# A change to a kernel

A Trainium2 kernel in Tile. Each change is traced through the code before it is run; then its result is given, and at the end why.

## The kernel

This version passes the check below. Parts that the changes do not touch are left out, as marked.

~~~python
from contextlib import ExitStack
import concourse.bass as bass
import concourse.tile as tile
from concourse import mybir
from concourse._compat import with_exitstack
F32 = mybir.dt.float32
I32 = mybir.dt.int32
AF = mybir.ActivationFunctionType
ALU = mybir.AluOpType
AX = mybir.AxisListType
P = 128
NEG = -9000000000000000.0
@with_exitstack
def gat_kernel(
    ctx: ExitStack,
    tc: tile.TileContext,
    xT,
    xn,
    xkvT,
    qT,
    adj,
    wsT,
# ... lines 23 to 33 left out
):
    nc = tc.nc
    B, F, N = xT.shape
    NG, L = adj.shape[3], adj.shape[4]
    H, DH = 16, 32
    C = F // P
    HL = P // DH
    NT = N // P
    BM = B * NG
    S = 2 * NG
    W = H * S
    ND = NG - 1
    WD = H * 2 * ND
    R = P // HL
    HN = (N - NG) // 2
    SCALE = float(1.0 / DH**0.5)
    PSUM = bass.MemoryType.PSUM
    DRAM = bass.MemoryType.DRAM
    const = ctx.enter_context(tc.tile_pool(name="const", bufs=1))
    dram = ctx.enter_context(tc.tile_pool(name="dram", bufs=1, space=DRAM))
    load = ctx.enter_context(tc.tile_pool(name="load", bufs=2))
    sfp = ctx.enter_context(tc.tile_pool(name="sfp", bufs=3))
    msk = ctx.enter_context(tc.tile_pool(name="msk", bufs=2))
    ps_s = ctx.enter_context(tc.tile_pool(name="ps_s", bufs=2, space=PSUM))
    acc = {}
    def bank(name, at=None):
        tag = {} if at is None else {"bufs": 1}
        return acc["pool"].tile([P, 512], F32, tag="acc" if at is None else f"acc{at}", name=name, **tag)
    ctx.enter_context(tc.manual_schedule())
    ws_v = const.tile([P, C, F], F32, name="ws_v")
    ws_s = const.tile([P, 4, 2, F // 2], F32, name="ws_s")
    qw = const.tile([P, C, B], F32, name="qw")
    bo = const.tile([P, C], F32, name="bo")
    wb_sb = const.tile([P, L], F32, name="wb_sb")
    bb_sb = const.tile([P, 1], F32, name="bb_sb")
    kvn = const.tile([P, C, BM], F32, name="kvn")
    g0 = const.tile([P, C, WD], F32, name="g0")
    zero = const.tile([P, HL * 2 * DH], F32, name="zero")
    cq_d = dram.tile([B, H, 2, NG], F32, name="cq_d")
    vw_d = dram.tile([2, C, BM, P], F32, name="vw_d")
    bd_d = dram.tile([C, B, 32, HL, 2, DH], F32, name="bd_d")
    g_d = dram.tile([C * C, P, B - 2, WD // C], F32, name="g_d")
    g1_d = dram.tile([C * C, P, WD // C], F32, name="g1_d")
    nz_d = dram.tile([B, N], F32, name="nz_d")
    xs, xns, rss, adjs, nzs, sfs, cqs, gs, vds = {}, {}, {}, {}, {}, {}, {}, {}, {}
    adds, fulls, wts, outs, held, sf_ps, conds, prods = {}, {}, {}, [], [None] * 3, {}, {}, {}
    sums, parts, us, done = {}, {}, {}, {}
    def behind(one, other):
        if other is not None:
            info = mybir.DependencyInfo(mybir.DependencyClass.Sync, mybir.DependencyReason.DATA)
            tc.add_manual_dep(one.ins, other.ins.name, info, reason="loads in turn")
    def load_x(b, ks=range(C), ins=None):
        if ks[0] == 0:
            xs[b] = load.tile([P, C, N], F32, tag="x", name=f"x{b}", bufs=3)
        at = slice(ks[0], ks[-1] + 1)
        behind(nc.sync.dma_start(xs[b][:, at], xT[b].rearrange("(c p) n -> p c n", p=P)[:, at]), ins)
    def load_xn(b, h, ins=None):
        t = xns[b, h] = load.tile([P, 2, F], F32, tag="xn", name=f"xn{b}_{h}")
        behind(nc.sync.dma_start(t, xn[b].rearrange("(p j) f -> p j f", j=4)[:, 2 * h : 2 * h + 2]), ins)
    def load_adj(b, h, ins=None):
        t = adjs[b, h] = load.tile([P, 2, S * L], I32, tag="adj", name=f"adj{b}_{h}", bufs=3)
        a = adj[b, h * 2 * P : (h + 1) * 2 * P].rearrange("(t p) d m l -> p t (d m l)", p=P)
        behind(nc.sync.dma_start(t, a), ins)
    def load_cq(b):
        cqs[b] = load.tile([P, HL, S], F32, tag="cq", name=f"cq{b}")
        for a in range(HL):
            nc.sync.dma_start(
                cqs[b][bass.ts(a, R)].rearrange("p h m -> p (h m)"),
                cq_d[b : b + 1, bass.ts(a, HL)].rearrange("b h d m -> b (h d m)").partition_broadcast(R),
            )
    def load_keys(b, ks=range(C), ins=None):
        if ks[0] == 0:
            gs[b] = gp.tile([P, C, WD], F32, tag="g", name=f"g{b}")
        src = g1_d if b == 1 else g_d[:, :, b - 2]
        at = slice(C * ks[0], C * (ks[-1] + 1))
        to = gs[b].rearrange("p c (a w) -> p (c a) w", a=C)[:, at]
        behind(nc.sync.dma_start(to, src.rearrange("x p w -> p x w")[:, at]), ins)
    def load_values(b):
        vds[b] = gp.tile([P, HL, 2, DH], F32, tag="vd", name=f"vd{b}", bufs=1)
        for c in range(C):
            nc.sync.dma_start(
                vds[b][bass.ts(c, 32)].rearrange("p e i g -> p (e i g)"), bd_d[c, b].rearrange("r e i g -> r (e i g)")
            )
    def clear_blocks(zero):
        nc.sync.dma_start(
            bd_d.rearrange("c b r e i g -> (c b r) (e i g)").rearrange("(n p) w -> p n w", p=P),
            zero.unsqueeze(1).to_broadcast([P, C * B * 32 // P, HL * 2 * DH]),
        )
    def blocks():
        bb = bd_d.rearrange("c b r e i g -> (c b) r e i g")
        vv = vw_d.rearrange("d c (b m) (e g) -> d (c b) m e g", m=NG, e=HL)
        for e in range(HL):
            for i in range(2):
                j = (e * S) // 32 + i
                for d in range(2):
                    lo = max(e * S + d * NG, 32 * j)
                    hi = min(e * S + (d + 1) * NG, 32 * j + 32)
                    if lo < hi:
                        m, r = lo - e * S - d * NG, lo - 32 * j
                        nc.sync.dma_start(bb[:, r : r + hi - lo, e, i], vv[d, :, m : m + hi - lo, e])
    def row_sum(b, j):
        if j == 0:
            rss[b] = msk.tile([P, 4], F32, tag="rs", name=f"rs{b}")
        t = xns[b, j // 2]
        nc.scalar.activation(t[:, j % 2], t[:, j % 2], AF.Identity, accum_out=rss[b][:, j : j + 1])
    def row_mask(b, queue=nc.sync):
        t = msk.tile([P, 4], F32, tag="nz4", name=f"nz4_{b}")
        nc.gpsimd.tensor_scalar(t, rss[b], 0.0, 0.0, ALU.is_equal, ALU.is_equal)
        queue.dma_start(nz_d[b].rearrange("(p j) -> p j", j=4), t)
    def load_nz(b, ins=None):
        nzs[b] = load.tile([P, N], F32, tag="nz", name=f"nz{b}")
        behind(nc.sync.dma_start(nzs[b], nz_d[b : b + 1].partition_broadcast(P)), ins)
    def row_sums(b):
        t = rss[b] = load.tile([P, 2, F], F32, tag="xn", name=f"rx{b}")[:, 0]
        nc.gpsimd.tensor_add(t, xs[b][:, 0], xs[b][:, 1])
        for k in range(2, C):
            nc.gpsimd.tensor_add(t, t, xs[b][:, k])
    def row_flags(b):
        ps = bank(f"ps_nz{b}")
        nc.tensor.matmul(ps[:, :N], ones, rss[b], start=True, stop=True)
        nzs[b] = load.tile([P, N], F32, tag="nz", name=f"nz{b}")
        nc.vector.tensor_scalar(nzs[b], ps[:, :N], 0.0, None, ALU.not_equal)
    def self_feat(b, f, h, parts=((0, range(C)), (1, range(C)))):
        lo, hi = max(NG, h * N // 2), (h + 1) * N // 2
        for i, ks in parts:
            if (i, ks[0]) == (0, 0):
                if (f, h) == (0, 0):
                    new_self(b)
                held[0] = bank(f"ps_sf{b}_{f}{h}", 3 if (f, h) == (1, 1) else None)
            for k in ks:
                for a in range(HL):
                    nc.tensor.matmul(
                        held[0][bass.ts(a, R), i * N // 2 : i * N // 2 + hi - lo],
                        ws_v[:, k, bass.ds((2 * f + i) * P + a * R, R)], xs[b][:, k, lo:hi],
                        start=(k == 0), stop=(k == C - 1),
                    )
            if (i, ks[-1]) == (1, C - 1):
                sf_ps[b, f, h] = held[0]
    def self_copy(b, f, h):
        lo, hi = max(NG, h * N // 2), (h + 1) * N // 2
        ps = sf_ps.pop((b, f, h))
        for i in range(2):
            nc.vector.scalar_tensor_tensor(
                sfs[b][:, 2 * f + i, lo:hi], nzs[b][:, lo:hi], qw[:, 2 * f + i, b : b + 1],
                ps[:, i * N // 2 : i * N // 2 + hi - lo], ALU.mult, ALU.add,
            )
    def weight_sums():
        (a11, a12), (a21, a22) = [[ws_v[:, 2 * j : 2 * j + 2, bass.ts(i, F // 2)] for j in range(2)] for i in range(2)]
        s1, s2, s3, s4 = (ws_s[:, i] for i in range(4))
        nc.gpsimd.tensor_add(s1, a21, a22)
        nc.gpsimd.tensor_sub(s2, s1, a11)
        nc.gpsimd.tensor_sub(s3, a11, a21)
        nc.gpsimd.tensor_sub(s4, a12, s2)
    def half(l):
        return slice(NG + l * HN, NG + (l + 1) * HN)
    def x_block(b, j, l):
        return xs[b][:, 2 * j : 2 * j + 2, half(l)]
    def x_sum(b, n):
        t = sums[b, n] = xsum.tile([P, 2, HN], F32, tag=f"t{n}", name=f"t{b}_{n}")
        one, two = {
            1: lambda: (x_block(b, 0, 1), x_block(b, 0, 0)),
            2: lambda: (x_block(b, 1, 1), sums[b, 1]),
            3: lambda: (x_block(b, 1, 1), x_block(b, 0, 1)),
            4: lambda: (x_block(b, 1, 0), sums[b, 2]),
        }[n]()
        nc.gpsimd.tensor_sub(t, one, two)
    def product(b, n):
        w, x = {
            1: ((0, 0), lambda: x_block(b, 0, 0)),
            2: ((0, 1), lambda: x_block(b, 1, 0)),
            3: (3, lambda: x_block(b, 1, 1)),
            4: ((1, 1), lambda: sums[b, 4]),
            5: (0, lambda: sums[b, 1]),
            6: (1, lambda: sums[b, 2]),
            7: (2, lambda: sums[b, 3]),
        }[n]
        x = x()
        if n == 1:
            parts[b, "a"] = [bank(f"ps_a{b}_{i}", i) for i in range(2)]
        if n == 2:
            parts[b, "d"] = bank(f"ps_d{b}", 2)
        if n == 5:
            parts[b, "c"] = bank(f"ps_c{b}", 3)
        for i in range(2):
            for k in range(2):
                for a in range(HL):
                    at = i * P + a * R
                    if isinstance(w, tuple):
                        lhs = ws_v[:, 2 * w[1] + k, bass.ds(w[0] * F // 2 + at, R)]
                    else:
                        lhs = ws_s[:, w, k, bass.ds(at, R)]
                    if n in (2, 3, 5):
                        to = parts[b, "d" if n == 2 else "c"][bass.ts(a, R), bass.ts(i, HN)]
                        start = k == 0 if n == 2 else (n, i, k) == (5, 0, 0)
                        stop = k == 1 if n == 2 else (n, i, k) == (3, 1, 1)
                    else:
                        to = parts[b, "a"][i][bass.ts(a, R), :HN]
                        start, stop = (n, k) == (1, 0), (n, k) == (4, 1)
                    nc.tensor.matmul(to, lhs, x[:, k], start=start, stop=stop, skip_group_check=n != 2)
    def partial(b, n, f, l, to=None):
        if to is None:
            to = us[b, n] = xsum.tile([P, 2, HN], F32, tag=f"u{n}", name=f"u{b}_{n}")
        for i in range(2):
            done["partial"] = nc.vector.scalar_tensor_tensor(
                to[:, i], nzs[b][:, half(l)], qw[:, 2 * f + i, b : b + 1], parts[b, "a"][i][:, :HN],
                ALU.mult, ALU.add,
            )
    def block(b, f, l):
        return sfs[b][:, 2 * f : 2 * f + 2, half(l)]
    def joined(b, n, key, f, l):
        nc.vector.tensor_add(
            block(b, f, l), parts[b, key][:, : 2 * HN].rearrange("p (i n) -> p i n", i=2), us.pop((b, n))
        )
    def new_self(b):
        sfs[b] = sfp.tile([P, C, N], F32, tag="sf", name=f"sf{b}")
        nc.scalar.copy(sfs[b][:, :, :NG], kvn[:, :, bass.ts(b, NG)])
    def mask_mul(b, h):
        a = adjs[b, h].rearrange("p t (m l) -> p (t m) l", l=L)
        p = prods[b, h] = (msk if h == 0 or b == 0 else xsum).tile(
            [P, 2 * S, L + 1], F32, tag="prod", name=f"prod{b}_{h}", bufs=1
        )
        if b == 0:
            nc.scalar.copy(p[:, :, :L], a)
            nc.gpsimd.tensor_mul(p[:, :, :L], p[:, :, :L], wb_sb.unsqueeze(1).to_broadcast([P, 2 * S, L]))
        else:
            for l in range(L):
                nc.scalar.activation(p[:, :, l], a[:, :, l], AF.Identity, scale=wb_sb[:, l : l + 1])
    def mask_count(b, h):
        a = adjs[b, h]
        cond = msk.tile([P, 2 * S], F32, tag="cond", name=f"cond{b}_{h}")
        nc.vector.tensor_reduce(cond, a.rearrange("p t (m l) -> p (t m) l", l=L), AX.X, ALU.add)
        nc.gpsimd.tensor_scalar(prods[b, h][:, :, L], cond, 0.0, NEG, ALU.is_le, ALU.mult)
    def mask_sum(b, h):
        add = conds[b, h] = msk.tile([P, 2 * S], F32, tag="add", name=f"add{b}_{h}")
        done["masks"] = nc.vector.tensor_reduce(add, prods.pop((b, h)), AX.X, ALU.add)
        adds[b, h] = msk.tile([P, 2, HL, S], F32, tag="both", name=f"both{b}_{h}")
    def mask_spread(b, h, quarters=range(4)):
        add = conds[b, h]
        for a in quarters:
            for g in range(HL):
                r = bass.ts(g, R)
                nc.scalar.copy(adds[b, h][bass.ts(a, R), :, g], add[r].rearrange("p (t m) -> p t m", t=2))
    def full_add(b, nt):
        f = fulls[b, nt] = msk.tile([P, H * S], F32, tag="full", name=f"full{b}_{nt}").rearrange(
            "p (g h m) -> p g h m", g=HL, m=S
        )
        shape = [P, HL, HL, S]
        nc.gpsimd.tensor_add(
            f, cqs[b].unsqueeze(1).to_broadcast(shape),
            adds[b, nt // 2][:, nt % 2].unsqueeze(2).to_broadcast(shape),
        )
    def scores(b, nt, g, bank, ks=range(C)):
        keys = gs[b].rearrange("p c (a w) -> p c a w", a=HL)
        whole = len(ks) == C
        for j in range(2):
            for k in ks:
                for a in range(HL):
                    nc.tensor.matmul(
                        bank[bass.ts(a, R), bass.ts(j, WD // HL)],
                        sfs[b][:, k, bass.ds(nt * P + (2 * g + j) * R, R)], keys[:, k, a],
                        start=(k == 0 and (whole or j == 0)), stop=(k == C - 1 and (whole or j == 1)),
                    )
    def softmax_view(f):
        return f.rearrange("p (a g) h (d m) -> p a (g h d) m", a=2, m=NG)
    full = [P, 2, H, NG]
    def weigh(b, nt, ps, between=None):
        f = softmax_view(fulls.pop((b, nt)))
        nc.vector.tensor_add(
            f[:, :, :, 1:], ps[:, :, : WD // 2].rearrange("p g (h m) -> p g h m", m=ND), f[:, :, :, 1:]
        )
        mx = ps[:, 0, WD // 2 : WD // 2 + 2 * H].rearrange("p (g h) -> p g h", g=2)
        nc.vector.tensor_reduce(mx, f, AX.X, ALU.max)
        if between is not None:
            between()
        s = soft.tile(full, F32, tag="s", name=f"s{b}_{nt}", bufs=3)
        nc.vector.tensor_sub(s, f, mx.unsqueeze(3).to_broadcast(full))
        return s
    def expo(s):
        sw = s.rearrange("p a h m -> p (a h m)")
        done["exp"] = nc.scalar.activation(sw, sw, AF.Exp)
    def weigh_half(b, nt, bank, s, a):
        f = softmax_view(fulls[b, nt])[:, a]
        nc.vector.tensor_add(
            f[:, :, 1:], bank[:, : WD // 2].rearrange("p (h m) -> p h m", m=ND), f[:, :, 1:]
        )
        mx = bank[:, WD // 2 : WD // 2 + H]
        nc.vector.tensor_reduce(mx, f, AX.X, ALU.max)
        nc.vector.tensor_sub(s[:, a], f, mx.unsqueeze(2).to_broadcast([P, H, NG]))
        nc.scalar.activation(s[:, a], s[:, a], AF.Exp)
    def normal_half(b, nt, s, a, engine):
        sm = soft.tile([P, H], F32, tag="smh", name=f"sm{b}_{nt}{a}")
        nc.vector.tensor_reduce(sm, s[:, a], AX.X, ALU.add)
        nc.vector.reciprocal(sm, sm)
        engine.tensor_mul(s[:, a], s[:, a], sm.unsqueeze(2).to_broadcast([P, H, NG]))
    def turn_half(b, nt, s, a):
        nc.vector.transpose(
            wts[b][:, nt, bass.ts(a, W // 2)], s[:, a].rearrange("p h m -> p (h m)")
        )
    def normal(b, nt, s):
        sm = soft.tile([P, 2, H], F32, tag="sm", name=f"sm{b}_{nt}")
        nc.vector.tensor_reduce(sm, s, AX.X, ALU.add)
        nc.vector.reciprocal(sm, sm)
        done["normal"] = nc.gpsimd.tensor_mul(s, s, sm.unsqueeze(3).to_broadcast(full))
    def turn(b, nt, s):
        if nt == 0:
            wts[b] = work.tile([P, NT, W], F32, tag="wt", name=f"wt{b}")
        nc.vector.transpose(wts[b][:, nt], s.rearrange("p a h m -> p (a h m)"))
    def attend(b, banks, tiles=slice(0, NT), start=True, stop=True):
        wt = wts[b][:, tiles].rearrange("p t (g w) -> p (t g) w", g=HL)
        for i in range(2):
            for e in range(HL):
                j = e * S // 32 + i
                for a in range(HL):
                    r = bass.ts(a, R)
                    nc.tensor.matmul(
                        banks[a][bass.ts(e, DH)].rearrange("p (t n) -> p t n", n=32),
                        vds[b][r, e, i], wt[r, :, bass.ts(j, 32)],
                        start=start and i == 0, stop=stop and i == 1,
                    )
    def finish(b, o, banks):
        for c in range(C):
            add = nc.vector.tensor_add(o[:, c], banks[c], sfs[b][:, c])
            if c == 0:
                done["add"] = add
        for c in range(C):
            relu = nc.scalar.activation(o[:, c], o[:, c], AF.Relu, bias=bo[:, c : c + 1])
            if c == 0:
                done["relu"] = relu
    def residual(b, c, o):
        nc.gpsimd.tensor_add(o[:, c], o[:, c], xs[b][:, c])
        outs.append((b, c, o))
    def store():
        for b, c, o in outs:
            nc.sync.dma_start(out[b, bass.ts(c, P)], o[:, c])
        outs.clear()
    with tc.tile_pool(name="setup", bufs=1) as sp, tc.tile_pool(name="ps_acc", bufs=4, space=PSUM) as acc["pool"]:
        wq_sb = sp.tile([P, 2, C, F], F32, name="wq_sb")
        wo_sb = sp.tile([P, 2, C, F], F32, name="wo_sb")
        khD = sp.tile([P, 2 * C, B * ND], F32, name="khD")
        kvT = sp.tile([P, C, BM], F32, name="kvT")
        q_sb = sp.tile([P, C, B], F32, name="q_sb")
        sel = sp.tile([P, B], F32, name="sel")
        bs_sb = sp.tile([P, C], F32, name="bs_sb")
        bk_sb = sp.tile([P, 2, C], F32, name="bk_sb")
        bq_sb = sp.tile([P, 2, C], F32, name="bq_sb")
        bo_sb = sp.tile([P, 2, C], F32, name="bo_sb")
        bqw = sp.tile([P, 2, C], F32, name="bqw")
        bqbd = sp.tile([P, 2, C, DH], F32, name="bqbd")
        ones = sp.tile([P, P], F32, name="ones")
        br_sb = sp.tile([P, F], F32, name="br_sb")
        ws_q = load.tile([P, C, F], F32, tag="x", name="ws_q", bufs=3)
        wk_sb = [sfp.tile([P, C, F], F32, tag="sf", name=f"wk{d}") for d in range(2)]
        with tc.tile_pool(name="setup_k", bufs=1) as sk:
            xkv = sk.tile([P, C, BM], F32, name="xkv")
            nzk = sk.tile([P, BM], F32, name="nzk")
            rsk = sk.tile([P, BM], F32, name="rsk")
            nc.vector.memset(ones, 1.0)
            ps_q = ps_s.tile([P, 2, 512], F32, tag="s", name="ps_q4")
# ... lines 392 to 403 left out
            def rows(sb, src, queue=nc.sync):
                queue.dma_start(sb, src.rearrange("(c p) f -> p c f", p=P))
            def kv_rows(k, queue=nc.sync):
                rows(xkv[:, k : k + 1], xkvT[bass.ts(k, P)])
                rows(ws_v[:, k : k + 1], wsT[bass.ts(k, P)], queue)
# ... lines 409 to 435 left out
            def kv_terms(fc, k):
                for a in range(HL):
                    nc.tensor.matmul(
                        kv_ps[fc][bass.ts(a, R), :BM], ws_v[:, k, bass.ds(fc * P + a * R, R)], xkv[:, k],
                        start=(k == 0), stop=(k == C - 1),
                    )
# ... lines 442 to 448 left out
            q4 = sk.tile([P, F], F32, name="q4")
# ... lines 450 to 454 left out
            ps = ps_s.tile([P, 2, 512], F32, tag="s", name="ps_q")
# ... lines 456 to 466 left out
            for fc in range(C):
                qp = sk.tile([P, B, NG], F32, tag="qp", name=f"qp{fc}", bufs=4)
# ... lines 469 to 478 left out
            def key_rows(d, jc):
# ... lines 480 to 487 left out
                kh0 = msk.tile([P, B], F32, tag="kh0", name=f"kh0{d}{jc}", bufs=4)
# ... lines 489 to 494 left out
            def bias_terms(d, c):
                t = msk.tile([P, H * S], F32, tag="full", name=f"bqt{d}{c}")[:, :F]
                nc.vector.scalar_tensor_tensor(
                    t, wq_sb[:, d, c], 1.0, br_sb, ALU.mult, ALU.mult, accum_out=bqw[:, d, c : c + 1],
                )
            def biases():
                nc.vector.tensor_add(bqw, bqw, bq_sb)
                for hl in range(HL):
                    nc.vector.tensor_scalar(
                        bqbd[bass.ts(hl, DH), :, :, hl], bqw[bass.ts(hl, DH)], SCALE, None, ALU.mult
                    )
                nc.vector.tensor_add(bo, bo_sb[:, 0], bo_sb[:, 1])
                nc.vector.tensor_add(bo, bo, bs_sb)
        with tc.tile_pool(name="setup_g", bufs=4) as sg:
            def bias_scores(d):
# ... lines 510 to 515 left out
                if d == 0:
                    stages["c"] = load.tile([P, 2, F], F32, tag="xn", name="c")
# ... lines 518 to 529 left out
            def values(t, ds, k):
# ... lines 531 to 540 left out
                if k == C - 1:
                    v = msk.tile([P, H * S], F32, tag="full", name=f"v{t}{ds[0]}")[:, :F]
# ... lines 543 to 549 left out
            HB = B // 2
            def keys(runs):
                pairs = [ps_s.tile([P, 2, 512], F32, tag="s", name=f"ps_g{runs[0]}{i}") for i in range(2)]
# ... lines 553 to 563 left out
                for fc, hg, d, lo, hi in runs:
                    n = (hi - lo) * HB * ND
                    if (fc, hg) not in stages:
                        stages[fc, hg] = sg.tile([P, B, HL, 2, ND], F32, tag="st", name=f"st{fc}{hg}")
# ... lines 568 to 584 left out
            def self_step(b, f, h, i, k):
                self_feat(b, f, h, ((i, (k,)),))
                if (i, k) == (1, C - 1):
                    self_copy(b, f, h)
# ... lines 589 to 610 left out
            rest = [(d, hg) for hg in range(C) for d in range(2)]
            first = None
            for n, runs in enumerate(bursts):
                for i in range(len(rest)):
                    if i < (4 if n == 0 else 1) or any(fc == 0 and (d, hg) == rest[0] for fc, hg, d, _, _ in runs):
                        key_rows(*rest.pop(0))
                keys(runs)
                if rest:
                    for d in range(2):
                        bias_terms(d, n)
                    continue
                first = n if first is None else first
                for kind in plan[n - first] if n - first < len(plan) else ():
                    f, args = steps[kind].pop(0)
                    f(*args)
# ... lines 626 to 633 left out
                    row_sums(1)
                if n == 13:
                    weight_sums()
                if 10 < n < 15:
                    mask_spread(0, 0, (n - 11,))
                if n == 15:
                    mask_mul(0, 1)
# ... lines 641 to 644 left out
    acc["pool"] = ctx.enter_context(tc.tile_pool(name="ps_loop", bufs=1, space=PSUM))
    soft = ctx.enter_context(tc.tile_pool(name="soft", bufs=2))
    gp = ctx.enter_context(tc.tile_pool(name="gp", bufs=2))
    work = ctx.enter_context(tc.tile_pool(name="work", bufs=2))
    xsum = ctx.enter_context(tc.tile_pool(name="xsum", bufs=1))
    ident = ctx.enter_context(tc.tile_pool(name="one", bufs=1)).tile([P, P], F32, name="ident")
    gs[0] = g0
    with tc.manual_schedule():
        load_keys(1)
        def put_self(banks, lo, hi, q):
            nc.tensor.matmul(
                banks[q][:, : (hi - lo) * P], ident, biased[:, q, lo * P : hi * P], start=True, stop=False
            )
        prev = None
        o = None
        banks = None
        for b in range(B):
            more = b + 1 < B
            if b == 1:
                nc.gpsimd.memset(ident, 0.0)
                nc.gpsimd.affine_select(
                    out=ident, in_=ident, pattern=[[-1, P]], compare_op=ALU.not_equal, fill=1.0,
                    base=0, channel_multiplier=1,
                )
            for nt in range(NT):
                last = not more
                final = last and nt == NT - 1
                store()
                if b == 0 and nt == 1:
                    load_adj(1, 0)
                    load_cq(1)
# ... lines 676 to 678 left out
                    load_xn(2, 1)
                if b == 0 and nt == 2:
                    blocks()
                if nt == 2 and last or nt == 3 and b == 0:
                    load_values(b)
                if final:
                    ps = [bank(f"ps_s{b}_{nt}{g}", g) for g in range(2)]
                else:
                    pair = ps_s.tile([P, 2, 512], F32, tag="s", name=f"ps_s{b}_{nt}")
                    ps = [pair[:, g] for g in range(2)]
                s = None
                if nt == 0:
                    if b == 0:
                        for g in range(2):
                            scores(b, nt, g, ps[g])
                        mask_sum(b, 1)
                    else:
                        mask_mul(b, 1)
                        product(b, 4)
                        for g in range(2):
                            scores(b, nt, g, ps[g], range(2))
                        normal(*prev)
                        partial(b, 4, 1, 0, block(b, 1, 0))
                        if more:
                            load_x(b + 1, range(2), done["exp"])
                            load_x(b + 1, range(2, C), done["partial"])
                        for g in range(2):
                            scores(b, nt, g, ps[g], range(2, C))
                        if more:
                            row_mask(b + 1)
# ... lines 709 to 711 left out
                        mask_sum(b, 1)
                        if more:
                            load_adj(b + 1, 0, done["masks"])
                    mask_spread(b, 1, (0, 1))
                    if last:
                        biased = work.tile([P, C, N], F32, tag="o", name="biased")
                        for c in (2, 3):
                            nc.scalar.activation(biased[:, c], sfs[b][:, c], AF.Identity, bias=bo[:, c : c + 1])
                    s = weigh(b, nt, pair)
                    expo(s)
                    mask_spread(b, 1, (2, 3))
                    if prev is not None:
                        turn(*prev)
                    full_add(b, 1)
                    if more:
                        x_sum(b + 1, 1)
                    else:
                        for c in (2, 3):
                            nc.gpsimd.tensor_add(biased[:, c, N - P :], biased[:, c, N - P :], xs[b][:, c, N - P :])
                if nt == 1:
                    if b > 0:
                        joined(b, 2, "c", 0, 1)
                    if b > 0 and more:
                        load_nz(b + 1, done["exp"])
                        load_cq(b + 1)
                    normal(*prev)
                    if b > 0 and more:
                        load_adj(b + 1, 1, done["normal"])
                    if b == 0:
                        self_feat(0, 1, 1)
                    for g in range(2):
                        scores(b, nt, g, ps[g])
                    if b == 0:
                        self_copy(0, 1, 1)
                    if last:
                        for c in (0, 1):
                            nc.scalar.activation(biased[:, c], sfs[b][:, c], AF.Identity, bias=bo[:, c : c + 1])
                    s = weigh(b, nt, pair)
                    expo(s)
# ... lines 751 to 755 left out
                    if last:
                        for c in (0, 1):
                            nc.gpsimd.tensor_add(biased[:, c], biased[:, c], xs[b][:, c])
                if nt == 2:
                    if more:
                        mask_mul(b + 1, 0)
                    else:
                        full_add(b, NT - 1)
                    if b > 0:
                        banks = [bank(f"ps_o{b - 1}_{q}", q) for q in range(4)]
                        attend(b - 1, banks)
                        o = work.tile([P, C, N], F32, tag="o", name=f"o{b - 1}")
                        finish(b - 1, o, banks)
                        if b + 2 < B:
                            load_xn(b + 2, 0, done["add"])
                            load_xn(b + 2, 1, done["relu"])
                    normal(*prev)
                    for g in range(2):
                        scores(b, nt, g, ps[g])
                    if more:
                        product(b + 1, 1)
                        product(b + 1, 2)
                    s = weigh(b, nt, pair, (lambda: partial(b + 1, 1, 0, 0)) if more else None)
                    expo(s)
                    turn(*prev)
                    if b > 0 and more:
                        load_keys(b + 1, range(2), done["exp"])
                    if more:
                        full_add(b, NT - 1)
                    if b > 0:
                        for c in (0, 1):
                            residual(b - 1, c, o)
                if nt == 3 and more:
                    mask_count(b + 1, 0)
                    product(b + 1, 6)
# ... lines 791 to 799 left out
                    if b > 0:
                        load_keys(b + 1, range(2, C), done["masks"])
                    mask_spread(b + 1, 0)
                    for g in range(2):
# ... lines 804 to 815 left out
                if final:
                    normal(*prev)
                    o_last = gp.tile([P, C, WD], F32, tag="g", name=f"o{b}")[:, :, :N]
                    pair = ps_s.tile([P, 2, 512], F32, tag="s", name=f"ps_o{b}_0")
                    most = [pair[:, q] for q in range(2)]
                    most += [bank(f"ps_o{b}_{q}", q) for q in (2, 3)]
                    for g in range(2):
                        scores(b, nt, g, ps[g])
                    for q in range(4):
                        put_self(most, 0, NT - 1, q)
                    s = soft.tile(full, F32, tag="s", name=f"s{b}_{nt}", bufs=3)
                    weigh_half(b, nt, ps[0], s, 0)
# ... lines 828 to 839 left out
        pair = ps_s.tile([P, 2, 512], F32, tag="s", name=f"ps_o{b}_0_2")
        rest = [pair[:, q] for q in range(2)]
        rest += [bank(f"ps_o{b}_{q}_2", q - 2) for q in (2, 3)]
        for lo, hi, banks in ((0, NT - 1, most), (NT - 1, NT, rest)):
            if banks is rest:
                for q in range(4):
                    put_self(rest, lo, hi, q)
            attend(b, [t[:, : (hi - lo) * P] for t in banks], slice(lo, hi), False)
        def end(lo, hi, banks, q):
            ns = slice(lo * P, hi * P)
            nc.vector.tensor_max(o_last[:, q, ns], banks[q][:, : (hi - lo) * P], xs[b][:, q, ns])
        def send(c, lo, hi):
            nc.sync.dma_start(out_b[:, c : c + 2, lo * P : hi * P], o_last[:, c : c + 2, lo * P : hi * P])
        for q in range(2):
            end(0, NT - 1, most, q)
        send(0, 0, NT - 1)
        for q in (2, 3):
            w = (NT - 1) * P
            nc.scalar.activation(o_last[:, q, :w], most[q][:, :w], AF.Relu)
        for n in (2, 3):
            ns = slice(0, (NT - 1) * P)
            nc.gpsimd.tensor_add(o_last[:, n, ns], o_last[:, n, ns], xs[b][:, n, ns])
        send(2, 0, NT - 1)
        for q in range(4):
            end(NT - 1, NT, rest, q)
            if q % 2:
                send(q - 1, NT - 1, NT)
def kernel(**inputs):
    import numpy as np
# ... lines 869 to 872 left out
    mask = given["mask_BxSxSx11_ik0"]
    w = {k[len("L0_cond_"):]: v for k, v in given.items() if k.startswith("L0_cond_")}
    B, N, F = x.shape
    NG = 20
    def chunked(a):
        return np.moveaxis(a.reshape(*a.shape[:-1], F // P, P), -1, 0)
    host = {
        "xT": x.transpose(0, 2, 1),
        "xn": x,
        "xkvT": x[:, :NG].reshape(B * NG, F).T,
        "qT": chunked(given["cond_1024"]).transpose(0, 2, 1),
        "adj": np.stack([mask[:, :, :NG], mask[:, :NG].transpose(0, 2, 1, 3)], axis=2),
        "wsT": w["W_self"].T,
        "b_self": chunked(w["b_self"]),
# ... lines 887 to 898 left out
    for name, a in host.items():
        a = np.ascontiguousarray(a)
        arrays[f"in_{name}"] = a
        args.append(nc.dram_tensor(f"in_{name}", a.shape, mybir.dt.from_np(a.dtype), kind="ExternalInput").ap())
    args.append(nc.dram_tensor("out_T", (B, F, N), F32, kind="ExternalOutput").ap())
# ... lines 904 to 908 left out
~~~

## The check

Each version is built for the chip and then run in the instruction-level simulator with its race detector on. The run must end, and the outputs must be finite and agree with the reference within bounds. A version can fail by a data race, a semaphore race, a deadlock, NaN or inf, wrong values, a read of memory that it has not written, or a refusal by the build. The simulator fills memory that was never written with NaN and refuses most reads of bytes that still belong to an earlier tile. Tile gives a tile its slot at its first write; tiles of one tag take their slots in the order in which the code first writes them, while other ready work may be reordered; a deadlock over slots is found when the kernel is built.

## Change 1, to the kernel above

~~~diff
--- before.py
+++ after.py
@@ -45,6 +45,10 @@
     ND = NG - 1
     WD = H * 2 * ND
     R = P // HL
+    HA = 2
+    RA = P // HA
+    HH = H // HA
+    WA = WD // HA
     HN = (N - NG) // 2
     SCALE = float(1.0 / DH**0.5)
     PSUM = bass.MemoryType.PSUM
@@ -95,11 +99,11 @@
         a = adj[b, h * 2 * P : (h + 1) * 2 * P].rearrange("(t p) d m l -> p t (d m l)", p=P)
         behind(nc.sync.dma_start(t, a), ins)
     def load_cq(b):
-        cqs[b] = load.tile([P, HL, S], F32, tag="cq", name=f"cq{b}")
-        for a in range(HL):
+        cqs[b] = load.tile([P, HH, S], F32, tag="cq", name=f"cq{b}")
+        for a in range(HA):
             nc.sync.dma_start(
-                cqs[b][bass.ts(a, R)].rearrange("p h m -> p (h m)"),
-                cq_d[b : b + 1, bass.ts(a, HL)].rearrange("b h d m -> b (h d m)").partition_broadcast(R),
+                cqs[b][bass.ts(a, RA)].rearrange("p h m -> p (h m)"),
+                cq_d[b : b + 1, bass.ts(a, HH)].rearrange("b h d m -> b (h d m)").partition_broadcast(RA),
             )
     def load_keys(b, ks=range(C), ins=None):
         if ks[0] == 0:
@@ -109,10 +113,11 @@
         to = gs[b].rearrange("p c (a w) -> p (c a) w", a=C)[:, at]
         behind(nc.sync.dma_start(to, src.rearrange("x p w -> p x w")[:, at]), ins)
     def load_values(b):
-        vds[b] = gp.tile([P, HL, 2, DH], F32, tag="vd", name=f"vd{b}", bufs=1)
-        for c in range(C):
+        vds[b] = gp.tile([P, HA, HL, 2, DH], F32, tag="vd", name=f"vd{b}", bufs=1)
+        for q in range(HL):
             nc.sync.dma_start(
-                vds[b][bass.ts(c, 32)].rearrange("p e i g -> p (e i g)"), bd_d[c, b].rearrange("r e i g -> r (e i g)")
+                vds[b][bass.ts(q, 32)].rearrange("p c e i g -> p c (e i g)"),
+                bd_d[bass.ts(q // HA, HA), b].rearrange("c r e i g -> r c (e i g)"),
             )
     def clear_blocks(zero):
         nc.sync.dma_start(
@@ -161,10 +166,10 @@
                     new_self(b)
                 held[0] = bank(f"ps_sf{b}_{f}{h}", 3 if (f, h) == (1, 1) else None)
             for k in ks:
-                for a in range(HL):
+                for a in range(HA):
                     nc.tensor.matmul(
-                        held[0][bass.ts(a, R), i * N // 2 : i * N // 2 + hi - lo],
-                        ws_v[:, k, bass.ds((2 * f + i) * P + a * R, R)], xs[b][:, k, lo:hi],
+                        held[0][bass.ts(a, RA), i * N // 2 : i * N // 2 + hi - lo],
+                        ws_v[:, k, bass.ds((2 * f + i) * P + a * RA, RA)], xs[b][:, k, lo:hi],
                         start=(k == 0), stop=(k == C - 1),
                     )
             if (i, ks[-1]) == (1, C - 1):
@@ -216,18 +221,18 @@
             parts[b, "c"] = bank(f"ps_c{b}", 3)
         for i in range(2):
             for k in range(2):
-                for a in range(HL):
-                    at = i * P + a * R
+                for a in range(HA):
+                    at = i * P + a * RA
                     if isinstance(w, tuple):
-                        lhs = ws_v[:, 2 * w[1] + k, bass.ds(w[0] * F // 2 + at, R)]
+                        lhs = ws_v[:, 2 * w[1] + k, bass.ds(w[0] * F // 2 + at, RA)]
                     else:
-                        lhs = ws_s[:, w, k, bass.ds(at, R)]
+                        lhs = ws_s[:, w, k, bass.ds(at, RA)]
                     if n in (2, 3, 5):
-                        to = parts[b, "d" if n == 2 else "c"][bass.ts(a, R), bass.ts(i, HN)]
+                        to = parts[b, "d" if n == 2 else "c"][bass.ts(a, RA), bass.ts(i, HN)]
                         start = k == 0 if n == 2 else (n, i, k) == (5, 0, 0)
                         stop = k == 1 if n == 2 else (n, i, k) == (3, 1, 1)
                     else:
-                        to = parts[b, "a"][i][bass.ts(a, R), :HN]
+                        to = parts[b, "a"][i][bass.ts(a, RA), :HN]
                         start, stop = (n, k) == (1, 0), (n, k) == (4, 1)
                     nc.tensor.matmul(to, lhs, x[:, k], start=start, stop=stop, skip_group_check=n != 2)
     def partial(b, n, f, l, to=None):
@@ -266,42 +271,40 @@
     def mask_sum(b, h):
         add = conds[b, h] = msk.tile([P, 2 * S], F32, tag="add", name=f"add{b}_{h}")
         done["masks"] = nc.vector.tensor_reduce(add, prods.pop((b, h)), AX.X, ALU.add)
-        adds[b, h] = msk.tile([P, 2, HL, S], F32, tag="both", name=f"both{b}_{h}")
-    def mask_spread(b, h, quarters=range(4)):
+        adds[b, h] = msk.tile([P, 2, HA, S], F32, tag="both", name=f"both{b}_{h}")
+    def mask_spread(b, h, halves=range(HA)):
         add = conds[b, h]
-        for a in quarters:
-            for g in range(HL):
-                r = bass.ts(g, R)
-                nc.scalar.copy(adds[b, h][bass.ts(a, R), :, g], add[r].rearrange("p (t m) -> p t m", t=2))
+        for a in halves:
+            for g in range(HA):
+                nc.scalar.copy(
+                    adds[b, h][bass.ts(a, RA), :, g], add[bass.ts(g, RA)].rearrange("p (t m) -> p t m", t=2)
+                )
     def full_add(b, nt):
         f = fulls[b, nt] = msk.tile([P, H * S], F32, tag="full", name=f"full{b}_{nt}").rearrange(
-            "p (g h m) -> p g h m", g=HL, m=S
+            "p (g h m) -> p g h m", g=HA, m=S
         )
-        shape = [P, HL, HL, S]
+        shape = [P, HA, HH, S]
         nc.gpsimd.tensor_add(
             f, cqs[b].unsqueeze(1).to_broadcast(shape),
             adds[b, nt // 2][:, nt % 2].unsqueeze(2).to_broadcast(shape),
         )
     def scores(b, nt, g, bank, ks=range(C)):
-        keys = gs[b].rearrange("p c (a w) -> p c a w", a=HL)
-        whole = len(ks) == C
-        for j in range(2):
-            for k in ks:
-                for a in range(HL):
-                    nc.tensor.matmul(
-                        bank[bass.ts(a, R), bass.ts(j, WD // HL)],
-                        sfs[b][:, k, bass.ds(nt * P + (2 * g + j) * R, R)], keys[:, k, a],
-                        start=(k == 0 and (whole or j == 0)), stop=(k == C - 1 and (whole or j == 1)),
-                    )
+        keys = gs[b].rearrange("p c (a w) -> p c a w", a=HA)
+        for k in ks:
+            for a in range(HA):
+                nc.tensor.matmul(
+                    bank[bass.ts(a, RA), :WA], sfs[b][:, k, bass.ds(nt * P + g * RA, RA)], keys[:, k, a],
+                    start=(k == 0), stop=(k == C - 1),
+                )
     def softmax_view(f):
-        return f.rearrange("p (a g) h (d m) -> p a (g h d) m", a=2, m=NG)
+        return f.rearrange("p g h (d m) -> p g (h d) m", m=NG)
     full = [P, 2, H, NG]
     def weigh(b, nt, ps, between=None):
         f = softmax_view(fulls.pop((b, nt)))
         nc.vector.tensor_add(
-            f[:, :, :, 1:], ps[:, :, : WD // 2].rearrange("p g (h m) -> p g h m", m=ND), f[:, :, :, 1:]
+            f[:, :, :, 1:], ps[:, :, :WA].rearrange("p g (h m) -> p g h m", m=ND), f[:, :, :, 1:]
         )
-        mx = ps[:, 0, WD // 2 : WD // 2 + 2 * H].rearrange("p (g h) -> p g h", g=2)
+        mx = ps[:, 0, WA : WA + 2 * H].rearrange("p (g h) -> p g h", g=2)
         nc.vector.tensor_reduce(mx, f, AX.X, ALU.max)
         if between is not None:
             between()
@@ -314,9 +317,9 @@
     def weigh_half(b, nt, bank, s, a):
         f = softmax_view(fulls[b, nt])[:, a]
         nc.vector.tensor_add(
-            f[:, :, 1:], bank[:, : WD // 2].rearrange("p (h m) -> p h m", m=ND), f[:, :, 1:]
+            f[:, :, 1:], bank[:, :WA].rearrange("p (h m) -> p h m", m=ND), f[:, :, 1:]
         )
-        mx = bank[:, WD // 2 : WD // 2 + H]
+        mx = bank[:, WA : WA + H]
         nc.vector.tensor_reduce(mx, f, AX.X, ALU.max)
         nc.vector.tensor_sub(s[:, a], f, mx.unsqueeze(2).to_broadcast([P, H, NG]))
         nc.scalar.activation(s[:, a], s[:, a], AF.Exp)
@@ -338,18 +341,24 @@
         if nt == 0:
             wts[b] = work.tile([P, NT, W], F32, tag="wt", name=f"wt{b}")
         nc.vector.transpose(wts[b][:, nt], s.rearrange("p a h m -> p (a h m)"))
-    def attend(b, banks, tiles=slice(0, NT), start=True, stop=True):
-        wt = wts[b][:, tiles].rearrange("p t (g w) -> p (t g) w", g=HL)
-        for i in range(2):
-            for e in range(HL):
-                j = e * S // 32 + i
-                for a in range(HL):
-                    r = bass.ts(a, R)
-                    nc.tensor.matmul(
-                        banks[a][bass.ts(e, DH)].rearrange("p (t n) -> p t n", n=32),
-                        vds[b][r, e, i], wt[r, :, bass.ts(j, 32)],
-                        start=start and i == 0, stop=stop and i == 1,
-                    )
+    def attend(b, banks, tiles=slice(0, NT), start=True, stop=True, turns=range(HA)):
+        wt = wts[b][:, tiles].rearrange("p t (g w) -> p (t g) w", g=HA)
+        for turned in turns:
+            ahead = done.get("attend") if turned else None
+            for i in range(2):
+                for e in range(HL):
+                    for q in range(HL):
+                        a, half = q // HA, q % HA
+                        c = half ^ turned
+                        r = bass.ts(q, 32)
+                        j = (c * HL + e) * S // 32 + i
+                        done["attend"] = nc.tensor.matmul(
+                            banks[HA * a + c][bass.ts(e, DH)].rearrange("p (t h n) -> p t h n", h=HA, n=32)[:, :, half],
+                            vds[b][r, c, e, i], wt[r, :, bass.ts(j, 32)],
+                            start=start and i == 0, stop=stop and i == 1,
+                        )
+                        behind(done["attend"], ahead)
+                        ahead = None
     def finish(b, o, banks):
         for c in range(C):
             add = nc.vector.tensor_add(o[:, c], banks[c], sfs[b][:, c])
@@ -634,7 +643,7 @@
                     row_sums(1)
                 if n == 13:
                     weight_sums()
-                if 10 < n < 15:
+                if 10 < n < 13:
                     mask_spread(0, 0, (n - 11,))
                 if n == 15:
                     mask_mul(0, 1)
@@ -712,14 +721,14 @@
                         mask_sum(b, 1)
                         if more:
                             load_adj(b + 1, 0, done["masks"])
-                    mask_spread(b, 1, (0, 1))
+                    mask_spread(b, 1, (0,))
                     if last:
                         biased = work.tile([P, C, N], F32, tag="o", name="biased")
                         for c in (2, 3):
                             nc.scalar.activation(biased[:, c], sfs[b][:, c], AF.Identity, bias=bo[:, c : c + 1])
                     s = weigh(b, nt, pair)
                     expo(s)
-                    mask_spread(b, 1, (2, 3))
+                    mask_spread(b, 1, (1,))
                     if prev is not None:
                         turn(*prev)
                     full_add(b, 1)
@@ -763,14 +772,16 @@
                         full_add(b, NT - 1)
                     if b > 0:
                         banks = [bank(f"ps_o{b - 1}_{q}", q) for q in range(4)]
-                        attend(b - 1, banks)
+                        attend(b - 1, banks, turns=(0,))
+                        scores(b, nt, 0, ps[0])
+                        attend(b - 1, banks, turns=(1,))
                         o = work.tile([P, C, N], F32, tag="o", name=f"o{b - 1}")
                         finish(b - 1, o, banks)
                         if b + 2 < B:
                             load_xn(b + 2, 0, done["add"])
                             load_xn(b + 2, 1, done["relu"])
                     normal(*prev)
-                    for g in range(2):
+                    for g in range(1 if b else 0, 2):
                         scores(b, nt, g, ps[g])
                     if more:
                         product(b + 1, 1)
~~~

### Trace

1. The hunks in order.
 - Constants: HA=2, RA=64, HH=8, WA=304.
 - `load_cq`: tile [P,8,40], two DMAs of 64 partitions.
 - `load_values`: `vd` tile [P,2,4,2,32], four DMAs of 32 partitions.
 - `self_feat`, `product`: two column tiles of 64 in place of four of 32.
 - `mask_sum`, `mask_spread`: `both` is [P,2,2,40], four copies of 64 partitions.
 - `full_add`: views with g=2, h=8.
 - `scores`: 64 tokens by 304 columns, ks outermost.
 - `softmax_view`, `weigh`, `weigh_half`: new views, `mx` at column 304.
 - `attend`: two turns, strided output, a manual edge between turns.
 - Setup: `mask_spread(0, 0, ...)` at n=11 and 12. Loop: spreads (0,) and (1,). At nt=2, `scores(b, nt, 0, ps[0])` moves between the two turns.

2. Sizes. F=512, C=4, R=32, NG=20, S=40, W=640, ND=19, WD=608, N=512, NT=4, HN=246. `WA` = 304 equals 8 heads x 2 x 19. One score output is 304 fp32, 1216 bytes, inside a 2 KiB bank. `mx` takes columns 304 to 335 of bank 0, or 304 to 319 of each bank in `weigh_half`; both lie below 512 and behind the scores.

3. Do the key columns come in the order the new view wants? `load_keys` still places four runs of 152 columns per chunk, run a holding heads 4a to 4a+3 as (head, d, m). With a=2, each view is two neighbouring runs: heads 8a to 8a+7. The producer lines are partly left out (keys, key_rows), but the load and the old view fix this layout. The old code read run a for head group a, so joining neighbours is exact.

4. Layout of a score row. Partition 64a+t holds head group a, token g*64+t. `cqs` on `bass.ts(a, 64)` gets heads 8a to 8a+7, 320 values. `adds[b,h][64a+t, :, g]` is `add[64g+t]`. `full_add` broadcasts these to [P,2,8,40]. The PSUM view [P,2,16,19] meets `f[:, :, :, 1:]` of [P,2,16,19]. All three operands agree on token and head. The ScalarE copies start at 0 or 64 and span 64 partitions.

5. Is every part of `both` written before its read? For b=0, h=0, n=11 gives half 0 and n=12 half 1. For h=1, (0,) and (1,) both precede `full_add(b, 1)`, which itself reads h=0. `mask_spread(b + 1, 0)` uses both halves by default. Each half runs g=0 and 1, so all 128 partitions and both g columns are filled. No NaN source here.

6. Column tiles. In `self_feat` and `product`, lhs columns `at` = i*128 + a*64, output partitions 64a to 64a+63: the same weight columns as before. A start matmul clears the bank on two quadrants. For "c", (5,0,0) clears quadrants 0-1, then 2-3; i=1 finds clear bits and overwrites. For "d", group i=0 finishes before i=1 starts. In `scores` at nt=0, k=0 starts and k=3 stops, with one column range per bank, so the split into range(2) and range(2,4) keeps one group per bank.

7. Transposed weights. The DVE transposes 32x32 blocks. Row group q = 2a+half holds tokens g*64+half*32+n. The free axis per g is 320 columns, ten blocks. Head (c,e) starts at (4c+e)*40: for c=0 at 0,40,80,120, blocks 0,1,2,3 with i adding 1; for c=1 at 160, exactly block 5, giving 5,6,7,8 plus i. Last block is 9, ending at 320. Row offset inside the block is 8e for either c, the same as in `blocks()`, whose r is `lo - 32*j` for one chunk.

8. Values. `vds[32q + r, c]` loads `bd_d[2*(q//2)+c, b, r]`. Source [32,2,256] matches destination [32,2,256], partitions only in dim 0. `attend` uses `vds[b][r, c, e, i]` and `banks[2a+c]`, so heads 8a+4c+e go to feature chunk 2a+c. Output view (t h n): token = t*64 + half*32 + n; eight t for 512 columns, two for the last 128. The rhs [32,8,32] has the same shape.

9. Bits in `attend`. Bank 0, quadrant e: turn 0 writes half 0 (q=0), i=0 starting and i=1 adding. Turn 1 writes half 1 (q=1), i=0 clearing bits over the whole bank and quadrant. Would that destroy half 0? The Trainium skill (PSUM) says the clear touches bits, not data. Half 0 has already had i=1, because `turned` is outermost. The sum stands.

10. Two row tiles in one bank? The Trainium skill (PSUM) warns that writes from different row tiles to one bank at once collide. In turn 0, q writes bank q only, as the old code did. In turn 1, q=0 writes bank 1, q=1 bank 0, q=2 bank 3, q=3 bank 2. The first turn-1 matmul carries `behind(done["attend"], ahead)` where `ahead` was read before the loop, namely turn 0's last matmul. The Trainium skill (TensorE) says matmuls start and complete in program order, so that one wait covers all of turn 0, and the later turn-1 matmuls queue behind it. The class is `Sync`, a real wait. The edge points backwards in order, so no cycle arises.

11. The final attends use start=False after `put_self`, which starts all columns of each bank. Turn 0 stops at i=1; turn 1 then adds in other columns. On the chip last_mm has no effect, and the bits are set for all columns. Turn 0's row tile for each bank is q, unchanged from before. `most` uses a pair plus acc2, acc3; `rest` uses a pair plus acc0, acc1, so they are disjoint. Whether the group check minds turn 1 after a stop is not shown; this remains a small risk.

12. Moved scores at nt=2: `ps[0]` is the pair of this nt, different banks from `banks`. `sfs[b]` for tokens 256 to 319 is complete after `joined` at nt=1. b=0 does range(0,2); b>0 does g=0 early and g=1 later, each once. The order of first writes within tag "s" is unchanged. The local `half` in `attend` hides no call there.

13. Space. `cq` grows 640 bytes x 2, `both` shrinks 640 x 2, `vd` grows 1024: net 1 KiB per partition. B is not printed, so a full total cannot be formed; growth is small.

14. Weighing: layouts, bits and shapes agree. The riskiest new access is turn 1's write into a bank that another row tile wrote in turn 0; `behind(done["attend"], ahead)` closes it. What remains is the group check's view of the stop in the final attends. The forecast is a pass.

Verdict before the run: it passes the check (chance of passing: 80 in 100).

### Result

The version failed with a data race.

~~~text
PsumBankConflict: PSUM bank conflict (core 0): PE WRITE(ps_o0_1_1481) and the earlier PE WRITE(ps_o0_1_1481) both use PSUM bank 6, partitions 0-31, and nothing orders them: the earlier instruction is PE instruction #704 and engine PE is only synchronized with PE instructions through #670. PSUM collision: two Tensor Engine matmuls from different row tiles (stationary operands at SBUF partitions 32 and 0, tiling mode 32x32) write the same PSUM bank quadrant (partitions 0-31 and 0-31) without ordering. The PE array runs different row tiles of one tiling mode concurrently; on trn2 this is NRT error 1004 (PSUM_COLLISION) at 4 or more fp32 columns per matmul and silently wrong sums at 1-2 columns.
Prior Instruction I-1501 :  PE Matmult out=[dt.float32@ps_o0_1_1481_set+32:[[512, 32], [64, 8], [1, 32]]] in=[dt.float32@wt0_1173_set+82112:[[2560, 32], [320, 8], [1, 32]], dt.float32@vd0_1256_set+16672:[[512, 32], [1, 32]]] start_tensor_calc=False stop_tensor_calc=True tile_size=(32, 32) tile_position=(32, 0) 
Current Instruction I-1524 :  PE Matmult out=[dt.float32@ps_o0_1_1481_set:[[512, 32], [64, 8], [1, 32]]] in=[dt.float32@wt0_1173_set+160:[[2560, 32], [320, 8], [1, 32]], dt.float32@vd0_1256_set+256:[[512, 32], [1, 32]]] start_tensor_calc=True stop_tensor_calc=False tile_size=(32, 32) tile_position=(0, 0) 
~~~

## Trying a fix

Current I-1524 is turn 1's first matmul (i=0, e=0, q=0, c=1): row tile 0 writes bank 1, ps_o0_1. Prior I-1501 is turn 0's q=1, i=1, e=0: row tile 32, the same bank and quadrant 0-31. Turn 0's 32 matmuls and eight score matmuls lie around them, yet PE is synchronized only through #670, short of #704. So `behind(done["attend"], ahead)`, TensorE upon TensorE, gave no completion wait; queue order does not separate row tiles. The line `banks[HA * a + c]` sets it off. A repair must keep row tiles out of one another's banks. Row tile q gets bank q, holding both chunks c side by side; `finish`, `put_self`, `end` and the closing Relu must follow that layout. The last attends share the slip.

~~~diff
--- before.py
+++ after.py
@@ -345,23 +345,24 @@
         wt = wts[b][:, tiles].rearrange("p t (g w) -> p (t g) w", g=HA)
         for turned in turns:
-            ahead = done.get("attend") if turned else None
             for i in range(2):
                 for e in range(HL):
                     for q in range(HL):
-                        a, half = q // HA, q % HA
-                        c = half ^ turned
+                        c = turned
                         r = bass.ts(q, 32)
                         j = (c * HL + e) * S // 32 + i
-                        done["attend"] = nc.tensor.matmul(
-                            banks[HA * a + c][bass.ts(e, DH)].rearrange("p (t h n) -> p t h n", h=HA, n=32)[:, :, half],
+                        nc.tensor.matmul(
+                            banks[q][bass.ts(e, DH)].rearrange("p (c t n) -> p c t n", c=HA, n=32)[:, c],
                             vds[b][r, c, e, i], wt[r, :, bass.ts(j, 32)],
-                            start=start and i == 0, stop=stop and i == 1,
+                            start=start and i == 0, stop=stop and i == 1 and (start or turned == HA - 1),
                         )
-                        behind(done["attend"], ahead)
-                        ahead = None
+    def row_part(t, q, lo, hi):
+        a = q // HA * HA
+        return t[:, a : a + HA, lo * P : hi * P].rearrange("p c (t h n) -> p c t h n", h=HA, n=32)[:, :, :, q % HA]
+    def bank_part(t, lo, hi):
+        return t[:, : (hi - lo) * P].rearrange("p (c t n) -> p c t n", c=HA, n=32)
     def finish(b, o, banks):
-        for c in range(C):
-            add = nc.vector.tensor_add(o[:, c], banks[c], sfs[b][:, c])
-            if c == 0:
+        for q in range(HL):
+            add = nc.vector.tensor_add(row_part(o, q, 0, NT), bank_part(banks[q], 0, NT), row_part(sfs[b], q, 0, NT))
+            if q == 0:
                 done["add"] = add
         for c in range(C):
@@ -662,7 +663,9 @@
         load_keys(1)
         def put_self(banks, lo, hi, q):
-            nc.tensor.matmul(
-                banks[q][:, : (hi - lo) * P], ident, biased[:, q, lo * P : hi * P], start=True, stop=False
-            )
+            for c in range(HA):
+                nc.tensor.matmul(
+                    bank_part(banks[q], lo, hi)[:, c], ident, row_part(biased, q, lo, hi)[:, c],
+                    start=c == 0, stop=False,
+                )
         prev = None
         o = None
@@ -858,6 +861,7 @@
             attend(b, [t[:, : (hi - lo) * P] for t in banks], slice(lo, hi), False)
         def end(lo, hi, banks, q):
-            ns = slice(lo * P, hi * P)
-            nc.vector.tensor_max(o_last[:, q, ns], banks[q][:, : (hi - lo) * P], xs[b][:, q, ns])
+            nc.vector.tensor_max(
+                row_part(o_last, q, lo, hi), bank_part(banks[q], lo, hi), row_part(xs[b], q, lo, hi)
+            )
         def send(c, lo, hi):
             nc.sync.dma_start(out_b[:, c : c + 2, lo * P : hi * P], o_last[:, c : c + 2, lo * P : hi * P])
@@ -866,6 +870,8 @@
         send(0, 0, NT - 1)
         for q in (2, 3):
-            w = (NT - 1) * P
-            nc.scalar.activation(o_last[:, q, :w], most[q][:, :w], AF.Relu)
+            for c in range(HA):
+                nc.scalar.activation(
+                    row_part(o_last, q, 0, NT - 1)[:, c], bank_part(most[q], 0, NT - 1)[:, c], AF.Relu
+                )
         for n in (2, 3):
             ns = slice(0, (NT - 1) * P)
~~~

Within `attend`, each bank now has one row tile as its writer, so queue order is enough and no edge is needed. Both chunks still fill 512 columns, or 384 and 128 in the final calls; banks 0 and 1 serve chunks 0 and 1, so `send` keeps its pairs. The risks are access patterns with three free dimensions, the group check after `put_self` writes two column ranges, and left-out lines that read `most`. A pass is likely. Chance of passing: 79 in 100.

The patched version passed the check.

The pass confirms the cause: one row tile per bank within `attend` cures the fault without an edge, and the split turns and early `scores` stay. The try's sentence "A repair must keep row tiles out of one another's banks." is too strict: a real wait for turn 0's completion before turn 1 writes would also order the two row tiles. The patch adds instructions: `put_self` issues two matmuls per bank in place of one, the closing Relu four calls in place of two. The final attends were mended too, but neither they nor the moved `stop` were tested alone, and the patched version was not run on a chip.

## Why change 1 failed

The deciding rule stands in the message, and step 10 names the hazard: different row tiles of one tiling mode must not write one bank quadrant without ordering. TensorE queue order does not supply that ordering. Before the change, `banks[a]` with `r = bass.ts(a, R)` kept one row tile per bank. Each `attend` matmul over all four tiles writes 256 columns, so an overlap on a chip would mean error 1004.

The trace in hindsight. Step 10 found the right place and the right banks, then closed it wrongly: "The class is `Sync`, a real wait." That was read off the name `DependencyClass.Sync`. No printed line of the kernel showed that an edge from PE to PE yields a semaphore wait, and the printed calls of `behind` had otherwise tied DMAs to other engines' instructions.

Matmuls do start and complete in program order, as step 10 says, but without a real wait that does not exclude overlap: an earlier matmul can still be writing when one from another row tile starts.

Step 11 saw only a group-check risk in the final attends. They ran both turns by default with the same swap and no `scores` between, so they likely carried the same fault; the run stopped before showing it, and the patched version mends both places together.

Step 14 repeats the error of step 10: it names the riskiest access and says that `behind(done["attend"], ahead)` closes it. The layout and bit counts of steps 7 to 9 recount correctly.

To carry over. When a change lets a second row tile write a PSUM bank quadrant that another row tile wrote, do not accept TensorE queue order or a manual edge between two TensorE instructions as a completion wait. Check that each bank quadrant keeps one row tile among the matmuls of one tiling mode, or that a real wait for the earlier matmul's completion or an explicit drain comes before the second row tile writes there.
